# A change to a kernel

A Trainium2 kernel in Tile. Each change is traced through the code before it is run; then its result is given, and at the end why.

## The inputs

The reference program's inputs, by name, type and shape:

~~~text
x: float32 [12500, 256]
src: int32 [200000]
dst: int32 [200000]
edge_weight: float32 [200000]
L0_gnn_W: float32 [2, 4, 256, 32]
L0_gnn_b: float32 [2, 4, 32]
L0_gnn_att: float32 [1, 4, 64]
L0_gnn_scale: float32 [2, 4, 32]
L0_gnn_offset: float32 [2, 4, 32]
L1_gnn_W_msg: float32 [512, 256]
L1_gnn_b_msg: float32 [256]
L1_gnn_W_upd: float32 [512, 256]
L1_gnn_b_upd: float32 [256]
L1_gnn_gamma: float32 [256]
L1_gnn_beta: float32 [256]
~~~

## The kernel

This version passes the check below. Parts that the changes do not touch are left out, as marked.

~~~python
from collections import defaultdict, deque
from contextlib import ExitStack
import concourse.bass as bass
import concourse.tile as tile
from concourse import mybir
from concourse._compat import with_exitstack
import concourse._compat as _compat
def _warn_once_fixed(msg, *args, **kwargs):
    kwargs.pop("level", None)
_compat.warn_once_per_call_stack = _warn_once_fixed
_compat.log.warn_once_per_call_stack = _warn_once_fixed
FT = mybir.dt.float32
FR = mybir.dt.float32r
BF = mybir.dt.bfloat16
I32 = mybir.dt.int32
AF = mybir.ActivationFunctionType
OP = mybir.AluOpType
AX = mybir.AxisListType
P = 128
D = 256
HD = 128
H = 4
GT = 14
# ... lines 24 to 30 stand in the diff
class Side:
    def __init__(self):
        self.due = defaultdict(deque)
        self.step = None
    def add(self, step, *pieces):
        for f in pieces:
            if f is not None:
                self.due[step].append(f)
    def begin(self, step):
        for k in sorted(k for k in self.due if k < step):
            self.run(k)
        self.step = step
    def pump(self):
        q = self.due.get(self.step)
        if q:
            q.popleft()()
    def run(self, step):
        q = self.due.pop(step, None)
        while q:
            q.popleft()()
    def end(self):
        self.run(self.step)
    def drain(self):
        for k in sorted(self.due):
            self.run(k)
@with_exitstack
def kernel_body(
    ctx: ExitStack,
    tc: tile.TileContext,
    x: bass.AP,
    src: bass.AP,
    dst: bass.AP,
    ew: bass.AP,
    w0: bass.AP,
    b0: bass.AP,
    att: bass.AP,
    sc0: bass.AP,
    of0: bass.AP,
    wm: bass.AP,
    bm: bass.AP,
# ... lines 71 to 75 left out
):
    nc = tc.nc
    N = x.shape[0]
    E = src.shape[0]
    NB = -(-N // P)
    NT = -(-E // P)
    GE = GT * P
    NG = -(-E // GE)
    ROWS = NB * P
# ... lines 85 to 89 left out
    fast.enter_context(tc.manual_schedule(engines={eng.PE, eng.Activation, eng.DVE, eng.SP}))
    sync_dep = mybir.DependencyInfo(mybir.DependencyClass.Sync, mybir.DependencyReason.DATA)
    consts = ctx.enter_context(tc.tile_pool(name="consts", bufs=1))
    dram = ctx.enter_context(tc.tile_pool(name="dram", bufs=1, space=bass.MemoryType.DRAM))
    tabs = [dram.tile([ROWS + KS * P, D], FT, name=f"tab{i}") for i in range(NTAB)]
    x1d = dram.tile([ROWS, D], FT, name="x1d")
    pd = dram.tile([ROWS, D], FT, name="pd")
    def bcast_row(ap1d, n):
        return ap1d.rearrange("(o n) -> o n", o=1).to_broadcast([P, n])
    NCH = -(-NT // P)
    srcf = consts.tile([P, NT], FT, name="srcf")
    rel = consts.tile([P, NT], FT, name="rel")
    srci = srcf.bitcast(I32)
    basei = consts.tile([1, NG], I32, name="basei")
    baseB = consts.tile([P, NG], FT, name="baseB")
    baseP = consts.tile([P, NG], FT, name="baseP")
    dcol = consts.tile([P, NG], FT, name="dcol")
    yx = consts.tile([P, NB, D], FT, name="yx")
    atts = consts.tile([P, NB, H], FT, name="atts")
    dpj = consts.tile([P, P], FT, name="dpj")
    ident = consts.tile([P, P], FT, name="ident")
    tri = consts.tile([P, KS * P], FT, name="tri")
    iotac = consts.tile([P, P], FT, name="iotac")
    pcol = consts.tile([P, 1], FT, name="pcol")
    dumpc = consts.tile([P, KS], FT, name="dumpc")
    ones = consts.tile([P, P], FT, name="ones")
    epsh = consts.tile([P, 1], FT, name="epsh")
    epsn = consts.tile([P, 1], FT, name="epsn")
# ... lines 118 to 122 left out
                   allow_small_or_imprecise_dtypes=True)
    nc.gpsimd.iota(dumpc, pattern=[[P, KS]], base=ROWS, channel_multiplier=1,
                   allow_small_or_imprecise_dtypes=True)
    nc.vector.memset(ones, 1.0)
    nc.vector.memset(epsh, EPS_H)
    nc.vector.memset(epsn, EPS_N)
    nc.vector.tensor_single_scalar(ident, dpj, 0.0, op=OP.is_equal)
    nc.vector.memset(tri, 1.0)
    nc.vector.tensor_single_scalar(tri[:, (KS - 1) * P:], dpj, 0.0, op=OP.is_ge)
    w0s = consts.tile([P, 2, 8, 32], FT, name="w0s")
    b0b = consts.tile([P, D], FT, name="b0b")
# ... lines 134 to 139 stand in the diff
            nc.scalar.dma_start(w0s[:, c], w0v[:, c])
        nc.scalar.dma_start(b0b, bcast_row(b0.rearrange("o h k -> (o h k)"), D))
        for o in range(2):
            nc.scalar.dma_start(atb[:, o], att[0:1, :, o * 32:(o + 1) * 32].to_broadcast([P, H, 32]))
        nc.scalar.dma_start(scb, bcast_row(sc0.rearrange("o h k -> (o h k)"), D))
        nc.scalar.dma_start(ofb, bcast_row(of0.rearrange("o h k -> (o h k)"), D))
    def base_reg(g):
        return nc.sync.value_load(basei[0:1, g:g + 1], min_val=0, max_val=N - P)
    with ExitStack() as l0:
        dcp = l0.enter_context(tc.tile_pool(name="dcp", bufs=1))
        meta = l0.enter_context(tc.tile_pool(name="meta", bufs=2))
        xin = l0.enter_context(tc.tile_pool(name="xin", bufs=3))
        feat = l0.enter_context(tc.tile_pool(name="feat", bufs=2))
        oh = l0.enter_context(tc.tile_pool(name="oh", bufs=2))
# ... lines 154 to 160 stand in the diff
        topc = dcp.tile([1, NG], FT, name="topc")
        nc.gpsimd.iota(topc, pattern=[[P, NG]], base=0, channel_multiplier=0,
                       allow_small_or_imprecise_dtypes=True)
        if NG > 1:
            nc.sync.dma_start(
                brow[:, 0:NG - 1],
                dst[0:(NG - 1) * GE].rearrange("(o g e) -> o g e", o=1, e=GE)[:, :, 0])
        nc.vector.memset(bf, 0.0)
        if NG > 2:
            nc.vector.tensor_scalar(bf[:, 1:NG - 1], brow[:, 1:NG - 1], float(N - P), None, op0=OP.min)
# ... lines 171 to 200 stand in the diff
        xw = {}
        er = {}
        xb = {}
        G = {}
        def load_group(g):
            if g < NG:
                b = base_reg(g)
                xw[g] = xin.tile([P, D], FT, name="xw")
                nc.sync.dma_start(xw[g], x[bass.ds(b, P), :])
            if g < NB:
                xb[g] = xin.tile([P, D], FT, name="xb")
                n = min(P, N - g * P)
                if n < P:
                    nc.vector.memset(xb[g], 0.0)
                nc.sync.dma_start(xb[g][:n], x[g * P:g * P + n, :])
        def feat_tasks(g):
            ww, bb = g < NG, g < NB
# ... lines 218 to 224 left out
            def transposes():
                tp = ps.tile([P, 512], FT, name="tp")
                if ww:
                    for c in range(2):
                        nc.tensor.transpose(tp[:, c * P:(c + 1) * P], xw[g][:, c * P:(c + 1) * P], ident)
                if bb:
                    for c in range(2):
                        nc.tensor.transpose(tp[:, (2 + c) * P:(3 + c) * P], xb[g][:, c * P:(c + 1) * P], ident)
                xT = feat.tile([P, 4, P], FT, name="xT")
                a, z = (0 if ww else 2), (4 if bb else 2)
                nc.scalar.copy(xT[:, a:z].rearrange("p c q -> p (c q)"), tp[:, a * P:z * P])
                st["xT"] = xT
            def offsets():
                nc.vector.tensor_tensor(yx[:, g, :], xb[g], ofb, op=OP.add)
            def project():
                fp = ps.tile([P, D], FT, name="fp", bufs=1)
                for o in range(o0, o1):
                    for c in range(2):
                        nc.tensor.matmul(
                            fp[:, o * HD:(o + 1) * HD], st["xT"][:, (2 + c) if o == 0 else c, :],
# ... lines 245 to 247 left out
            def bias():
                R = feat.tile([P, 2, HD], FT, name="R")
                nc.vector.tensor_tensor(flat(R), st["fp"][:, lo:hi], b0b[:, lo:hi], op=OP.add)
                nc.scalar.activation(flat(R), flat(R), AF.Relu)
                st["R"] = R
# ... lines 253 to 266 left out
            def leaky_n():
                st["an"] = feat.tile([P, H], FT, name="an")
                a = st["a"][:, H:2 * H]
                nc.vector.scalar_tensor_tensor(st["an"], a, 0.2, a, op0=OP.mult, op1=OP.max)
            def leaky_s():
                a = st["a"][:, 0:H]
                nc.vector.scalar_tensor_tensor(atts[:, g, :], a, 0.2, a, op0=OP.mult, op1=OP.max)
            def centre():
                F = feat.tile([P, 3, HD], FT, name="F", bufs=3)
                m = st["m"][:, o0 * H:o1 * H]
                nc.vector.tensor_tensor(heads(F), heads(st["R"]),
                                        m[:, :, None].to_broadcast([P, (o1 - o0) * H, 32]), op=OP.subtract)
                st["F"] = G[g] = F
                if bb:
                    st["q"] = feat.tile([P, HD], FT, name="q", bufs=1)
                    nc.scalar.activation(st["q"], F[:, 0], AF.Square)
            def attend():
                F = st["F"]
                nc.vector.tensor_tensor(F[:, 2].rearrange("p (h k) -> p h k", h=H),
                                        F[:, 1].rearrange("p (h k) -> p h k", h=H),
                                        st["an"][:, :, None].to_broadcast([P, H, 32]), op=OP.mult)
            def var():
                v = st["v"] = feat.tile([P, H], FT, name="v")
                nc.vector.tensor_reduce(v, st["q"].rearrange("p (h k) -> p h k", h=H), AX.X, OP.add)
                nc.scalar.activation(v, v, AF.Sqrt, bias=epsh, scale=1.0 / 32)
            def rstd():
                nc.vector.reciprocal(st["v"], st["v"])
            def norm():
                c = st["F"][:, 0].rearrange("p (h k) -> p h k", h=H)
                nc.vector.tensor_tensor(c, c, st["v"][:, :, None].to_broadcast([P, H, 32]), op=OP.mult)
            def scale():
                c = st["F"][:, 0]
                nc.vector.tensor_tensor(c, c, scb[:, 0:HD], op=OP.mult)
            def put():
                nc.vector.tensor_tensor(yx[:, g, 0:HD], yx[:, g, 0:HD], st["F"][:, 0], op=OP.add)
            def add(work, s):
                w = lambda f: f if ww else None
                k = lambda f: f if bb else None
                work.add(s - 9, transposes)
                work.add(s - 7, project)
                work.add(s - 5, bias, k(offsets))
                work.add(s - 4, att_mult, mean_sum, w(lambda: rel_group(g)))
                work.add(s - 3, att_sum, mean, centre)
# ... lines 310 to 316 stand in the diff
        nc.vector.tensor_scalar(baseP, baseB, pcol, None, op0=OP.add)
# ... lines 318 to 335 stand in the diff
        for g in range(NG):
            j = k = 0
            first[g] = len(steps)
            while j < ntile[g]:
                n = min(SUP[k], ntile[g] - j)
# ... lines 341 to 346 stand in the diff
        inflight = [[] for _ in range(NTAB)]
        def widths(s):
            g, j, n = steps[s]
            return [nrows(g * GT + j + i) for i in range(n)]
        def stage_row(s):
            g, j, n = steps[s]
            e0 = (g * GT + j) * P
            w = min(n * P, E - e0)
            rp = oh.tile([P, KS * P], I32, name="rp", bufs=3)
            nc.sync.dma_start(rp[:, :w], bcast_row(src[e0:e0 + w], w))
            rps[s] = rp
        def stage_sl(s):
            g, j, n = steps[s]
            t0 = g * GT + j
            w = widths(s)
            rp = rps.pop(s)
            o = oh.tile([P, KS, P], FT, name="o")
            sl = oh.tile([P, off[KS]], FT, name="sl")
            cn = oh.tile([P, KS], FT, name="cn")
            ix = oh.tile([P, KS], I32, name="ix", bufs=4)
            for i in reversed(range(n)):
                t, r, c = t0 + i, w[i], i * P + w[i]
                m0 = (KS - 1 - i) * P
                nc.vector.tensor_scalar(o[:r, i], iotac[:r], rel[:r, t:t + 1], adjc[:r, t:t + 1],
                                        op0=OP.is_equal, op1=OP.mult)
                work.pump()
                nc.vector.scalar_tensor_tensor(sl[:r, off[i]:off[i] + c], rp[:r, :c], srcf[:r, t:t + 1],
                                               tri[:r, m0:m0 + c], op0=OP.is_equal, op1=OP.mult,
# ... lines 375 to 377 left out
            for r, a, z in parts:
                if z > a:
                    nc.vector.scalar_tensor_tensor(cn[:r, a:z], cn[:r, a:z], 1.5, dumpc[:r, a:z],
                                                   op0=OP.is_gt, op1=OP.mult)
                    work.pump()
                    nc.vector.tensor_tensor(ix[:r, a:z], cn[:r, a:z], srcf[:r, t0 + a:t0 + z], op=OP.max)
            st[s] = (o, sl, ix)
        def stage_m(s):
            g, j, n = steps[s]
            w = widths(s)
            o, sl, ix = st[s]
            mp = ps.tile([P, KS * P], FT, name="mp")
            for i in reversed(range(n)):
                r, c = w[i], i * P + w[i]
                nc.tensor.matmul(mp[:, :c], o[:r, i], sl[:r, off[i]:off[i] + c],
                                 start=(i == n - 1), stop=(i == 0))
            M = oh.tile([P, KS * P], FT, name="M")
            c = (n - 1) * P + w[-1]
            nc.scalar.copy(M[:, :c], mp[:, :c])
            st[s] = (M, ix)
        def stage_b(s):
            g, j, n = steps[s]
            w = widths(s)
            M, ix = st.pop(s)
            Gw = G[g][:, 1:3].rearrange("p o k -> p (o k)")
            tab = 0 if s < LEAD else s % NTAB
            before, now = inflight[tab], []
            for i0 in range(0, n, 2):
                m = min(2, n - i0)
                op = ps.tile([P, 2, D], FT, name="op")
# ... lines 408 to 411 left out
                if w[i0 + m - 1] == P:
                    nc.scalar.copy(ms[:, :m], op[:, :m])
                else:
                    for i in range(m):
                        nc.scalar.copy(ms[:w[i0 + i], i], op[:w[i0 + i], i])
                for i in range(m):
                    r = w[i0 + i]
                    ins = nc.gpsimd.indirect_dma_start(
                        out=tabs[tab][:, :],
                        out_offset=bass.IndirectOffsetOnAxis(ap=ix[:r, i0 + i:i0 + i + 1], axis=0),
                        in_=ms[:r, i], in_offset=None, compute_op=OP.add).ins
                    for p in now:
                        tc.declare_no_dep(ins, p, reason="the rows of a run are distinct")
                    for p in before:
                        tc.add_manual_dep(ins, p.name, sync_dep, reason="the run before it on this table")
                    now.append(ins)
# ... lines 428 to 433 stand in the diff
            feat_tasks(g)(work, s)
        for s in range(last + 1):
            if s + 2 < last:
                stage_row(s + 2)
            work.begin(s)
            if s < last:
                stage_sl(s)
                stage_m(s)
            if s >= 1:
# ... lines 443 to 465 stand in the diff
        ps = bar.enter_context(tc.tile_pool(name="ps1", bufs=3, space=bass.MemoryType.PSUM))
        nbat = -(-NB // BB)
        S = {}
        nc.vector.tensor_copy(srci, srcf)
        def bload(q):
            b = q * BB
            n = min(BB, NB - b)
            S[q] = sp.tile([P, BB, D], FT, name="S")
            for i in range(NTAB):
                v = tabs[i][b * P:(b + n) * P, :].rearrange("(b p) w -> p b w", p=P)
# ... lines 476 to 481 left out
        bs = {}
        def span(q):
            b = q * BB
            return b, min(BB, NB - b)
        def heads_a(q):
            b, n = span(q)
            A = bw.tile([P, BB, HD], FT, name="A", bufs=3)
            Q = bw.tile([P, BB, HD], FT, name="Q")
            nc.vector.tensor_tensor(A[:, :n].rearrange("p b (h k) -> p b h k", h=H),
                                    S[q][:, :n, 0:HD].rearrange("p b (h k) -> p b h k", h=H),
                                    atts[:, b:b + n, :, None].to_broadcast([P, n, H, 32]), op=OP.mult)
            nc.vector.tensor_tensor(A[:, :n], A[:, :n], S[q][:, :n, HD:D], op=OP.add)
            nc.scalar.activation(Q[:, :n], A[:, :n], AF.Square)
            bs[q] = {"A": A, "Q": Q}
        def heads_b(q):
            b, n = span(q)
            v = bw.tile([P, BB * H], FT, name="v")
            nc.vector.tensor_reduce(v[:, :n * H], bs[q]["Q"][:, :n].rearrange("p b (h k) -> p (b h) k", h=H),
                                    AX.X, OP.add)
            nc.scalar.activation(v[:, :n * H], v[:, :n * H], AF.Sqrt, bias=epsh, scale=1.0 / 32)
            bs[q]["v"] = v
        def heads_c(q):
            b, n = span(q)
            A, v = bs[q]["A"], bs[q]["v"]
            A3 = A[:, :n].rearrange("p b (h k) -> p (b h) k", h=H)
            nc.vector.reciprocal(v[:, :n * H], v[:, :n * H])
# ... lines 508 to 533 stand in the diff
            for c in range(2):
                nc.tensor.transpose(tp[:, c * P:(c + 1) * P], yx[:, b, c * P:(c + 1) * P], ident)
# ... lines 536 to 550 stand in the diff
                                  pts[q][:, :n])
        def proj(i):
            if 0 <= i < NB:
                proj_t(i)
            if 0 <= i - 2 < NB:
                proj_m(i - 2)
            if 0 <= i - 4 < NB:
# ... lines 558 to 565 stand in the diff
                heads_b(q - 1)
# ... lines 567 to 633 stand in the diff
            def total():
                aggs[g] = wk.tile([P, D], FT, name="ag")
                nc.scalar.copy(aggs[g], agg.pop(g))
            def shift():
                if g + 1 < NG:
                    se = wk.tile([P, P], FT, name="se")
                    nc.vector.tensor_scalar(se, dpj, dcol[:, g:g + 1], None, op0=OP.is_equal)
                    Q[g]["se"] = se
            def transposes():
                tp = ps.tile([P, D], FT, name="tp", bufs=1)
                for i in range(2):
                    nc.tensor.transpose(tp[:, c[i]], aggs[g][:, c[i]], ident)
                st["aT"] = wk.tile([P, D], FT, name="aT")
                nc.scalar.copy(st["aT"], tp)
            def upd(i):
                def f():
                    if i == 0:
                        st["up"] = ps.tile([P, D], FT, name="up", bufs=1)
                    a = Q[g]["xT"] if i < 2 else st["aT"]
                    nc.tensor.matmul(st["up"], a[:, c[i % 2]], wus[:, i, :], start=(i == 0), stop=(i == 3))
                return f
            def bias():
                st["h"] = wk.tile([P, D], FT, name="h")
                nc.vector.tensor_tensor(st["h"], st["up"], bub, op=OP.add)
                nc.scalar.activation(st["h"], st["h"], AF.Relu)
            def stats():
                st["bst"] = wk.tile([P, 6], FT, name="bst")
                nc.vector.bn_stats(st["bst"], st["h"])
            def aggr():
                st["mv"] = wk.tile([P, 2], FT, name="mv")
                st["rs"] = wk.tile([P, 1], FT, name="rs")
                nc.vector.bn_aggr(st["mv"], st["bst"])
                nc.scalar.activation(st["rs"], st["mv"][:, 1:2], AF.Sqrt, bias=epsn, scale=1.0)
            def recip():
                nc.vector.reciprocal(st["rs"], st["rs"])
            def apply(name):
                def f():
                    nm = wk.tile([P, 1], FT, name="nm")
                    nc.vector.scalar_tensor_tensor(nm, st["mv"][:, 0:1], -1.0, st["rs"], op0=OP.mult, op1=OP.mult)
                    y = st["h"] if name == "h" else wk.tile([P, D], FT, name=name)
                    nc.scalar.activation(y, st["h"], AF.Identity, bias=nm, scale=st["rs"])
                    st[name] = y
# ... lines 676 to 678 left out
            def store():
                nc.sync.dma_start(out[bass.ds(breg[g], P), :], st["o"])
            def add(work, s):
                work.add(s, total, shift)
                work.add(s + 1, transposes)
                for i in range(4):
                    work.add(s + 3 + i, upd(i))
                work.add(s + 7, bias)
                work.add(s + 8, stats, aggr)
                work.add(s + 9, recip, apply("h"), elem(gab, OP.mult))
                work.add(s + 10, elem(beb, OP.add))
                work.add(s + 11, elem(xw[g], OP.add))
                work.add(s + 12, stats, aggr)
                work.add(s + 13, recip, apply("o"))
                work.add(s + 14, store)
            return add
        steps = []
        first = {}
        npair = GT // 2
        for g in range(NG):
            first[g] = len(steps)
            for j in range(0, ntile[g], 2):
                steps.append((g, j, min(2, ntile[g] - j), j // 2))
        last = len(steps)
        gb = {}
        st = {}
        def gather(s):
            g, j, n, k = steps[s]
            gb[s] = gat.tile([P, 2, D], FT, name="gb")
            for i in range(n):
                t = g * GT + j + i
                r = nrows(t)
                nc.gpsimd.indirect_dma_start(
                    out=gb[s][:r, i], out_offset=None, in_=pd[:, :],
                    in_offset=bass.IndirectOffsetOnAxis(ap=srci[:r, t:t + 1], axis=0))
        def full(s):
# ... lines 715 to 727 stand in the diff
                if s % 2:
                    nc.vector.tensor_tensor(o, iotac[:, None, :].to_broadcast([P, 2, P]),
                                            rel[:, t0:t0 + 2, None].to_broadcast([P, 2, P]), op=OP.is_equal)
                else:
                    for i in range(n):
                        nc.scalar.activation(o[:, i], iotac, AF.Square, bias=rel[:, t0 + i:t0 + i + 1], scale=-1.0)
                    nc.scalar.activation(o, o, AF.Relu, bias=ones[:, 0:1], scale=-1.0)
            else:
                for i in range(n):
                    r = nrows(t0 + i)
                    nc.vector.tensor_scalar(o[:r, i], iotac[:r], rel[:r, t0 + i:t0 + i + 1], None, op0=OP.is_equal)
            qp = ps.tile([P, 2, D], FT, name="qp")
            for i in range(n):
                r = nrows(t0 + i)
                for k, q in enumerate(Q[g]["hl"]):
                    nc.tensor.matmul(qp[:r, i], oT[:, i * P:i * P + r], q, start=(k == 0), stop=(k == 1))
            work.pump()
            st[s] = (o, qp)
        def stage_b(s):
            g, j, n, k = steps[s]
            o, qp = st[s]
            z = gb[s]
            if full(s):
                nc.vector.tensor_tensor(z, qp, z, op=OP.add)
                work.pump()
                nc.scalar.activation(z, z, AF.Relu)
            else:
                for i in range(n):
                    r = nrows(g * GT + j + i)
                    nc.vector.tensor_tensor(z[:r, i], qp[:r, i], z[:r, i], op=OP.add)
                    nc.scalar.activation(z[:r, i], z[:r, i], AF.Relu)
            work.pump()
        def stage_c(s):
            g, j, n, k = steps[s]
            o, qp = st.pop(s)
            z = gb.pop(s)
            if j == 0:
                agg[g] = ps.tile([P, D], FT, name="agg")
            for i in range(n):
                r = nrows(g * GT + j + i)
                lastmm = g == 0 and j + i == ntile[g] - 1
                nc.tensor.matmul(agg[g], o[:r, i], z[:r, i], start=(j == 0 and i == 0), stop=lastmm)
            work.pump()
            if j + n == ntile[g]:
                if g > 0:
# ... lines 773 to 794 stand in the diff
                stage_b(s - 1)
                if s - 1 + GA < last:
                    gather(s - 1 + GA)
            if s >= 2:
                stage_c(s - 2)
            work.end()
        work.drain()
    flag = consts.tile([1, 1], I32, name="flag")
    with ExitStack() as fl:
        fp = fl.enter_context(tc.tile_pool(name="fl", bufs=1))
        ps = fl.enter_context(tc.tile_pool(name="psf", bufs=1, space=bass.MemoryType.PSUM))
        bad = fp.tile([P, 4], FT, name="bad")
        ext = fp.tile([P, 8], FT, name="ext")
        tail = E % P
        nf = E // P
        nc.vector.memset(ext, 0.0)
        views = [(rel[:, :nf], P, 127.0), (dcol, P, 128.0)]
        if tail:
            views.append((rel[:tail, nf:NT], tail, 127.0))
        nc.vector.memset(bad, 0.0)
        for i, (v, r, top) in enumerate(views):
# ... lines 816 to 822 left out
        pf = ps.tile([1, 1], FT, name="pf")
        nc.tensor.matmul(pf, bad[:, 3:4], ones[:, 0:1], start=True, stop=True)
# ... lines 825 to 827 left out
    with tc.If(rv > 0):
        slow_path(tc, x, src, dst, ew, out, dict(
            w0=w0s.rearrange("p c a k -> p c (a k)"), b0=b0b, att=atb.rearrange("p o h k -> p (o h k)"),
            sc=scb, of=ofb, wm=wms, bm=bmb, wu=wus, bu=bub, ga=gab, be=beb, ident=ident, tri=tri[:, (KS - 1) * P:],
            pcol=pcol, epsh=epsh, epsn=epsn))
def slow_path(tc, x, src, dst, ew, out, c):
    nc = tc.nc
    N, E = x.shape[0], src.shape[0]
    rn = max(r for r in range(1, P + 1) if N % r == 0)
    re = max(r for r in range(1, P + 1) if E % r == 0)
    with ExitStack() as ctx:
        dram = ctx.enter_context(tc.tile_pool(name="sdram", bufs=1, space=bass.MemoryType.DRAM))
        sb = ctx.enter_context(tc.tile_pool(name="ssb", bufs=1))
        ps = ctx.enter_context(tc.tile_pool(name="sps", bufs=1, space=bass.MemoryType.PSUM))
        table = lambda name, w, extra=0: dram.tile([N + extra, w], FT, name=name)
        gt, st, yt, at = table("s_g", D), table("s_sum", D, P), table("s_y", D), table("s_att", H)
        x1t, pt, qt, aggt = table("s_x1", D), table("s_p", D), table("s_q", D), table("s_agg", D, P)
        zero = sb.tile([P, D], FT, name="szero")
# ... lines 846 to 856 left out
        def transposed(t, r, name):
            tT = sb.tile([P, 2, r], FT, name=name)
            for i in range(2):
                tp = ps.tile([P, r], FT, name="stp")
                nc.tensor.transpose(tp, t[:, i * P:(i + 1) * P], c["ident"][:r, :r])
# ... lines 862 to 886 left out
        def norm(t, r, name):
            bst, mv, o = tile_(r, 6, name + "s"), tile_(r, 2, name + "a"), tile_(r, D, name)
# ... lines 889 to 916 left out
        with tc.For_i(0, N, rn) as i:
# ... lines 918 to 922 left out
            xT = transposed(xt, r, "sxT")
# ... lines 924 to 938 left out
            nc.vector.tensor_tensor(xt, xt, c["of"][:r], op=OP.add)
# ... lines 940 to 947 left out
        with tc.For_i(0, N, rn) as i:
            r, row = rn, bass.ds(i, rn)
            t, y, a = tile_(r, D, "st"), tile_(r, D, "sy"), tile_(r, H, "sat")
# ... lines 951 to 959 left out
            xT = transposed(x1, r, "sxT1")
# ... lines 961 to 964 left out
            nc.vector.tensor_tensor(q, product([(xT[:, k, :], c["wm"][:, 2 + k, :]) for k in range(2)], r, "sqp"),
                                    c["bm"][:r], op=OP.add)
# ... lines 967 to 973 left out
        with tc.For_i(0, N, rn) as i:
# ... lines 975 to 978 left out
            xT, aT = transposed(x1, r, "sxT2"), transposed(a, r, "saT")
            h = tile_(r, D, "sh")
            nc.vector.tensor_tensor(h, product([(xT[:, k, :], c["wu"][:, k, :]) for k in range(2)]
                                               + [(aT[:, k, :], c["wu"][:, 2 + k, :]) for k in range(2)], r, "su"),
                                    c["bu"][:r], op=OP.add)
            nc.scalar.activation(h, h, AF.Relu)
            y = norm(h, r, "shl")
            nc.vector.tensor_tensor(y, y, c["ga"][:r], op=OP.mult)
            nc.vector.tensor_tensor(y, y, c["be"][:r], op=OP.add)
# ... lines 988 to 992 left out
def kernel(**inputs):
# ... lines 994 to 1000 left out
    for name in _INS:
        a = _np.ascontiguousarray(inputs[name])
        arrays[f"in_{name}_dram"] = a
        args.append(nc.dram_tensor(f"in_{name}_dram", a.shape, _mybir.dt.from_np(a.dtype), kind="ExternalInput").ap())
    shape = inputs["x"].shape
    args.append(nc.dram_tensor("out_0_dram", shape, _mybir.dt.float32, kind="ExternalOutput").ap())
# ... lines 1007 to 1010 left out
~~~

## The check

Each version is built for the chip and then run in the instruction-level simulator with its race detector on. The run must end, and the outputs must be finite and agree with the reference within bounds. A version can fail by a data race, a semaphore race, a deadlock, NaN or inf, wrong values, a read of memory that it has not written, or a refusal by the build. The simulator fills memory that was never written with NaN and refuses most reads of bytes that still belong to an earlier tile. Tile gives a tile its slot at its first write; tiles of one tag take their slots in the order in which the code first writes them, while other ready work may be reordered; a deadlock over slots is found when the kernel is built.

## Change 1, to the kernel above

~~~diff
--- before.py
+++ after.py
@@ -24,7 +24,7 @@
 NTAB = 2
 SUP = (3, 3, 3, 3, 2)
 KS = max(SUP)
-LEAD = 2
+LEAD = 8
 BB = 4
 EPS_H = 1e-9
 EPS_N = 1e-5
@@ -134,6 +134,11 @@
     atb = consts.tile([P, 2, H, 32], FT, name="atb")
     scb = consts.tile([P, D], FT, name="scb")
     ofb = consts.tile([P, D], FT, name="ofb")
+    wmc = consts.tile([P, 2, D], FT, name="wmc")
+    wmr = []
+    mvs = consts.tile([P, NB, 2], FT, name="mvs")
+    rsd = consts.tile([P, NB], FT, name="rsd")
+    nmr = consts.tile([P, NB], FT, name="nmr")
     def load_l0_consts():
         w0v = w0.rearrange("o h (c p) k -> p c (o h) k", p=P)
         for c in range(2):
@@ -154,7 +159,7 @@
         msgp = l0.enter_context(tc.tile_pool(name="msgp", bufs=5))
         ps = l0.enter_context(tc.tile_pool(name="ps0", bufs=2, space=bass.MemoryType.PSUM))
         adjc = dcp.tile([P, NT], FT, name="adjc")
-        zero = dcp.tile([P, 4 * D], FT, name="zero")
+        zero = consts.tile([P, 4, D], FT, name="zero", tag="zw").rearrange("p c n -> p (c n)")
         nc.gpsimd.memset(zero, 0.0)
         brow = dcp.tile([1, NG], I32, name="brow")
         bf = dcp.tile([1, NG], FT, name="bf")
@@ -171,30 +176,33 @@
             nc.vector.tensor_tensor(bf[:, 1:NG - 1], bf[:, 1:NG - 1], topc[:, 1:NG - 1], op=OP.min)
         nc.vector.memset(bf[:, NG - 1:NG], float(N - P))
         nc.vector.tensor_copy(basei, bf)
-        def meta_chunk(c):
+        raw = {}
+        def meta_span(c):
             t0 = c * P
             nt = min(P, NT - t0)
-            full = min(nt, E // P - t0)
-            tail = E - (t0 + full) * P if full < nt else 0
-            pt = ps.tile([P, 512], FT, name="tp")
+            return t0, nt, min(nt, E // P - t0)
+        def meta_load(c):
+            t0, nt, full = meta_span(c)
+            raw[c] = []
             for i, ap in enumerate((src, dst, ew)):
                 r = meta.tile([P, P], ap.dtype, name=f"mr{i}")
-                if tail:
+                if full < nt:
                     nc.vector.memset(r[:nt], 0)
-                nc.sync.dma_start(r[:full], ap[t0 * P:(t0 + full) * P].rearrange("(r q) -> r q", q=P))
-                if tail:
-                    nc.sync.dma_start(r[full:nt, :tail],
+                if full:
+                    nc.sync.dma_start(r[:full], ap[t0 * P:(t0 + full) * P].rearrange("(r q) -> r q", q=P))
+                if full < nt:
+                    nc.sync.dma_start(r[full:nt, :E % P],
                                       ap[(t0 + full) * P:E].rearrange("(o q) -> o q", o=1))
-                if i < 2:
-                    f = meta.tile([P, P], FT, name=f"mf{i}")
-                    nc.vector.tensor_copy(f[:nt], r[:nt])
-                else:
-                    f = r
-                nc.tensor.transpose(pt[:, i * P:i * P + nt], f[:nt], ident[:nt, :nt])
-            sl = slice(t0, t0 + nt)
-            nc.vector.tensor_copy(srcf[:, sl], pt[:, 0:nt])
-            nc.vector.tensor_copy(rel[:, sl], pt[:, P:P + nt])
-            nc.vector.tensor_copy(adjc[:, sl], pt[:, 2 * P:2 * P + nt])
+                raw[c].append(r)
+        def meta_part(c, i):
+            t0, nt, full = meta_span(c)
+            f = r = raw[c][i]
+            if i < 2:
+                f = meta.tile([P, P], FT, name=f"mf{i}", bufs=1)
+                nc.vector.tensor_copy(f[:nt], r[:nt])
+            pt = ps.tile([P, 512], FT, name="tp")
+            nc.tensor.transpose(pt[:, :nt], f[:nt], ident[:nt, :nt])
+            nc.vector.tensor_copy((srcf, rel, adjc)[i][:, t0:t0 + nt], pt[:, :nt])
         def rel_group(g):
             sl = slice(g * GT, g * GT + ntile[g])
             nc.vector.tensor_scalar(rel[:, sl], rel[:, sl], baseB[:, g:g + 1], None, op0=OP.subtract)
@@ -310,7 +318,18 @@
                 work.add(s - 2, w(leaky_n), k(leaky_s), w(attend), k(var))
                 work.add(s - 1, k(rstd), k(norm), k(scale), k(put))
             return add
-        meta_chunk(0)
+        def zero_table(i, engine):
+            n = ROWS + KS * P
+            tv = tabs[i].rearrange("(p r) w -> p (r w)", p=P)
+            w = (n // P) * D
+            return [lambda k=k, z=min(4 * D, w - k): engine.dma_start(tv[:, k:k + z], zero[:, :z])
+                    for k in range(0, w, 4 * D)]
+        meta_load(0)
+        load_l0_consts()
+        for f in zero_table(0, nc.scalar):
+            f()
+        for i in range(3):
+            meta_part(0, i)
         bp = ps.tile([P, D], FT, name="fp", bufs=1)
         nc.tensor.matmul(bp[:, :NG], ones[0:1, :], bf, start=True, stop=True)
         nc.vector.tensor_copy(baseB, bp[:, :NG])
@@ -318,18 +337,6 @@
         nc.vector.memset(dcol, 0.0)
         if NG > 1:
             nc.vector.tensor_tensor(dcol[:, 0:NG - 1], baseB[:, 1:NG], baseB[:, 0:NG - 1], op=OP.subtract)
-        load_l0_consts()
-        for c in range(1, NCH):
-            meta_chunk(c)
-        def zero_table(i):
-            n = ROWS + KS * P
-            tv = tabs[i].rearrange("(p r) w -> p (r w)", p=P)
-            w = (n // P) * D
-            for k in range(0, w, 4 * D):
-                z = min(4 * D, w - k)
-                nc.sync.dma_start(tv[:, k:k + z], zero[:, :z])
-        for i in range(NTAB):
-            zero_table(i)
         work = Side()
         steps = []
         first = {}
@@ -341,6 +348,16 @@
                 steps.append((g, j, n))
                 j, k = j + n, k + 1
         last = len(steps)
+        def load_proj():
+            wmr.append(consts.tile([P, 4, D], FT, name="wms", tag="zw"))
+            nc.sync.dma_start(wmr[0], wm.rearrange("(c p) n -> p c n", p=P))
+        def centre_proj():
+            cs = ps.tile([P, 512], FT, name="tp")[:, :D]
+            for c in range(2):
+                nc.tensor.matmul(cs, ones, wmr[0][:, c, :], start=(c == 0), stop=(c == 1))
+            for c in range(2):
+                nc.vector.scalar_tensor_tensor(wmc[:, c, :], cs, -1.0 / D, wmr[0][:, c, :],
+                                               op0=OP.mult, op1=OP.add)
         off = [P * i * (i + 1) // 2 for i in range(KS + 1)]
         st = {}
         rps = {}
@@ -428,6 +445,16 @@
             inflight[tab] = now
         for s in range(min(2, last)):
             stage_row(s)
+        zeros = zero_table(1, nc.sync)
+        for k, f in enumerate(zeros):
+            work.add(k * LEAD // len(zeros), f)
+        work.add(LEAD, load_proj)
+        work.add(LEAD + 6, centre_proj)
+        for c in range(1, NCH):
+            s = max(0, c * P // 3 - 60) + 2 * c
+            work.add(s, lambda c=c: meta_load(c))
+            for i in range(3):
+                work.add(s + 4 + i, lambda c=c, i=i: meta_part(c, i))
         for g in range(max(NG, NB)):
             s = first[g] if g < NG else last + 8 + 5 * (g - NG)
             work.add(s - 14, lambda g=g: load_group(g))
@@ -443,23 +470,65 @@
                 stage_b(s - 1)
             work.end()
         work.drain()
-    rows = ctx.enter_context(tc.tile_pool(name="rows", bufs=3))
     late = ctx.enter_context(tc.tile_pool(name="late", bufs=1))
-    wms = late.tile([P, 4, D], FT, name="wms")
     wus = late.tile([P, 4, D], FT, name="wus")
     bmb = late.tile([P, D], FT, name="bmb")
     bub = late.tile([P, D], FT, name="bub")
     gab = late.tile([P, D], FT, name="gab")
     beb = late.tile([P, D], FT, name="beb")
-    nc.scalar.dma_start(wms, wm.rearrange("(c p) n -> p c n", p=P))
-    nc.scalar.dma_start(wus, wu.rearrange("(c p) n -> p c n", p=P))
-    for t, a in ((bmb, bm), (bub, bu), (gab, ga), (beb, be)):
-        nc.scalar.dma_start(t, bcast_row(a, D))
-    def load_rows(g, ap):
-        n = min(GE, E - g * GE)
-        t = rows.tile([P, GE], I32, name="erow")
-        nc.sync.dma_start(t[:, :n], bcast_row(ap[g * GE:g * GE + n], n))
-        return t
+    wms = wmr[0]
+    xin = ctx.enter_context(tc.tile_pool(name="xin1", bufs=4))
+    wk = ctx.enter_context(tc.tile_pool(name="wk", bufs=2))
+    def load_l1_consts():
+        nc.scalar.dma_start(wus, wu.rearrange("(c p) n -> p c n", p=P))
+        for t, a in ((bmb, bm), (bub, bu), (gab, ga), (beb, be)):
+            nc.scalar.dma_start(t, bcast_row(a, D))
+    def store_x1(b):
+        t = wk.tile([P, D], FT, name="x1b", bufs=3)
+        nc.scalar.activation(t, yx[:, b, :], AF.Identity, bias=nmr[:, b:b + 1], scale=rsd[:, b:b + 1])
+        nc.sync.dma_start(x1d[b * P:(b + 1) * P, :], t)
+    xw = {}
+    er = {}
+    Q = {}
+    agg = {}
+    aggs = {}
+    breg = {}
+    def load_group(g):
+        breg[g] = base_reg(g)
+        xw[g] = xin.tile([P, D], FT, name="xw")
+        nc.sync.dma_start(xw[g], x1d[bass.ds(breg[g], P), :])
+    def prep(g, ps, b1):
+        st = {}
+        c = [slice(0, P), slice(P, D)]
+        def transposes():
+            tp = ps.tile([P, D], FT, name="tp", bufs=b1)
+            for i in range(2):
+                nc.tensor.transpose(tp[:, c[i]], xw[g][:, c[i]], ident)
+            xT = wk.tile([P, D], FT, name="xT", bufs=3)
+            nc.scalar.copy(xT, tp)
+            Q[g] = {"xT": xT}
+        def mm0():
+            st["qp"] = ps.tile([P, D], FT, name="qm", bufs=b1 + (b1 > 1))
+            nc.tensor.matmul(st["qp"], Q[g]["xT"][:, c[0]], wms[:, 2, :], start=True, stop=False)
+        def mm1():
+            nc.tensor.matmul(st["qp"], Q[g]["xT"][:, c[1]], wms[:, 3, :], start=False, stop=True)
+        def bias():
+            st["qf"] = wk.tile([P, D], FT, name="qf", bufs=1)
+            nc.vector.tensor_tensor(st["qf"], st["qp"], bmb, op=OP.add)
+        def high():
+            st["qh"] = wk.tile([P, D], FR, name="qh")
+            nc.vector.tensor_copy(st["qh"], st["qf"])
+        def low():
+            ql = wk.tile([P, D], FR, name="ql")
+            nc.vector.tensor_tensor(ql, st["qf"], st["qh"].bitcast(FT), op=OP.subtract)
+            Q[g]["hl"] = (st["qh"], ql)
+        def add(work, s):
+            work.add(s, transposes)
+            work.add(s + 1, mm0)
+            work.add(s + 2, mm1)
+            work.add(s + 3, bias)
+            work.add(s + 4, high, low)
+        return add
     with ExitStack() as bar:
         sp = bar.enter_context(tc.tile_pool(name="sp", bufs=3))
         bw = bar.enter_context(tc.tile_pool(name="bw", bufs=2))
@@ -508,26 +577,19 @@
             nc.vector.tensor_tensor(A3, A3, v[:, :n * H, None].to_broadcast([P, n * H, 32]), op=OP.mult)
             nc.gpsimd.tensor_tensor(A[:, :n], A[:, :n], scb[:, None, HD:D].to_broadcast([P, n, HD]), op=OP.mult)
             nc.gpsimd.tensor_tensor(yx[:, b:b + n, HD:D], yx[:, b:b + n, HD:D], A[:, :n], op=OP.add)
-        def norm_a(q):
+        def stats(q):
             b, n = span(q)
             bst = bw.tile([P, BB, 6], FT, name="bst")
-            mv = bw.tile([P, BB, 2], FT, name="mv")
-            rs = bw.tile([P, BB], FT, name="rs")
             for i in range(n):
                 nc.vector.bn_stats(bst[:, i], yx[:, b + i, :])
             for i in range(n):
-                nc.vector.bn_aggr(mv[:, i], bst[:, i])
-            nc.scalar.activation(rs[:, :n], mv[:, :n, 1], AF.Sqrt, bias=epsn, scale=1.0)
-            bs[q]["mv"], bs[q]["rs"] = mv, rs
-        def norm_b(q):
+                nc.vector.bn_aggr(mvs[:, b + i], bst[:, i])
+            nc.scalar.activation(rsd[:, b:b + n], mvs[:, b:b + n, 1], AF.Sqrt, bias=epsn, scale=1.0)
+        def rstd(q):
             b, n = span(q)
-            mv, rs = bs[q]["mv"], bs[q]["rs"]
-            nm = bw.tile([P, BB], FT, name="nm")
-            nc.vector.reciprocal(rs[:, :n], rs[:, :n])
-            nc.vector.scalar_tensor_tensor(nm[:, :n], mv[:, :n, 0], -1.0, rs[:, :n], op0=OP.mult, op1=OP.mult)
-            for i in range(n):
-                nc.scalar.activation(yx[:, b + i, :], yx[:, b + i, :], AF.Identity,
-                                     bias=nm[:, i:i + 1], scale=rs[:, i:i + 1])
+            nc.vector.reciprocal(rsd[:, b:b + n], rsd[:, b:b + n])
+            nc.vector.scalar_tensor_tensor(nmr[:, b:b + n], mvs[:, b:b + n, 0], -1.0, rsd[:, b:b + n],
+                                           op0=OP.mult, op1=OP.mult)
         xTs, pts, pps = {}, {}, {}
         def proj_t(b):
             tp = ps.tile([P, D], FT, name="tp")
@@ -536,15 +598,15 @@
             xTs[b] = bw.tile([P, 2, P], FT, name="xT", bufs=4)
             nc.scalar.copy(xTs[b].rearrange("p c q -> p (c q)"), tp)
         def proj_m(b):
-            pp = ps.tile([P, D], FT, name="pp")
+            pp = ps.tile([P, D], FT, name="qm", bufs=4)
             for c in range(2):
-                nc.tensor.matmul(pp, xTs[b][:, c, :], wms[:, c, :], start=(c == 0), stop=(c == 1))
+                nc.tensor.matmul(pp, xTs[b][:, c, :], wmc[:, c, :], start=(c == 0), stop=(c == 1))
             pps[b] = pp
         def proj_s(b):
             q, i = b // BB, b % BB
             if i == 0:
                 pts[q] = bw.tile([P, BB, D], FT, name="pt")
-            nc.scalar.copy(pts[q][:, i], pps.pop(b))
+            nc.scalar.activation(pts[q][:, i], pps.pop(b), AF.Copy, scale=rsd[:, b:b + 1])
             if i == BB - 1 or b == NB - 1:
                 n = i + 1
                 nc.sync.dma_start(pd[q * BB * P:(q * BB + n) * P, :].rearrange("(b p) w -> p b w", p=P),
@@ -558,8 +620,18 @@
                 proj_s(i - 4)
         for q in range(min(3, nbat)):
             bload(q)
+        load_l1_consts()
+        early = Side()
+        for b in range(min(5, NB)):
+            early.add(8 + b // 2, lambda b=b: store_x1(b))
+        for g in range(min(2, NG)):
+            early.add(13 + g, lambda g=g: load_group(g))
+            prep(g, ps, 3)(early, 15 + 5 * g)
+        if NG > 2:
+            early.add(16, lambda: load_group(2))
         ok = lambda q: 0 <= q < nbat
         for q in range(nbat + 5):
+            early.begin(q)
             if ok(q):
                 heads_a(q)
             if ok(q - 1):
@@ -567,67 +639,22 @@
             pieces = list(range((q - 4) * BB, (q - 3) * BB)) if q < nbat + 4 else list(range(nbat * BB, NB + 4))
             for i in pieces[:2]:
                 proj(i)
-            if ok(q - 2):
-                norm_a(q - 2)
+            if ok(q - 3):
+                stats(q - 3)
             if ok(q - 1):
                 heads_c(q - 1)
-            if ok(q - 2):
-                norm_b(q - 2)
+            if ok(q - 3):
+                rstd(q - 3)
             for i in pieces[2:]:
                 proj(i)
             if ok(q + 3):
                 bload(q + 3)
+            early.end()
+        early.drain()
     with ExitStack() as l1:
-        xin = l1.enter_context(tc.tile_pool(name="xin1", bufs=4))
         gat = l1.enter_context(tc.tile_pool(name="gat", bufs=7))
         oh = l1.enter_context(tc.tile_pool(name="oh1", bufs=3))
-        wk = l1.enter_context(tc.tile_pool(name="wk", bufs=2))
         ps = l1.enter_context(tc.tile_pool(name="ps2", bufs=2, space=bass.MemoryType.PSUM))
-        def store_x1(b):
-            nc.sync.dma_start(x1d[b * P:(b + 1) * P, :], yx[:, b, :])
-        xw = {}
-        er = {}
-        Q = {}
-        agg = {}
-        aggs = {}
-        breg = {}
-        def load_group(g):
-            breg[g] = base_reg(g)
-            xw[g] = xin.tile([P, D], FT, name="xw")
-            nc.sync.dma_start(xw[g], x1d[bass.ds(breg[g], P), :])
-            er[g] = load_rows(g, dst)
-        def prep(g):
-            st = {}
-            c = [slice(0, P), slice(P, D)]
-            def transposes():
-                tp = ps.tile([P, D], FT, name="tp", bufs=1)
-                for i in range(2):
-                    nc.tensor.transpose(tp[:, c[i]], xw[g][:, c[i]], ident)
-                xT = wk.tile([P, D], FT, name="xT", bufs=3)
-                nc.scalar.copy(xT, tp)
-                Q[g] = {"xT": xT}
-            def mm0():
-                st["qp"] = ps.tile([P, D], FT, name="qm", bufs=1)
-                nc.tensor.matmul(st["qp"], Q[g]["xT"][:, c[0]], wms[:, 2, :], start=True, stop=False)
-            def mm1():
-                nc.tensor.matmul(st["qp"], Q[g]["xT"][:, c[1]], wms[:, 3, :], start=False, stop=True)
-            def bias():
-                st["qf"] = wk.tile([P, D], FT, name="qf", bufs=1)
-                nc.vector.tensor_tensor(st["qf"], st["qp"], bmb, op=OP.add)
-            def high():
-                st["qh"] = wk.tile([P, D], FR, name="qh")
-                nc.vector.tensor_copy(st["qh"], st["qf"])
-            def low():
-                ql = wk.tile([P, D], FR, name="ql")
-                nc.vector.tensor_tensor(ql, st["qf"], st["qh"].bitcast(FT), op=OP.subtract)
-                Q[g]["hl"] = (st["qh"], ql)
-            def add(work, s):
-                work.add(s, transposes)
-                work.add(s + 1, mm0)
-                work.add(s + 2, mm1)
-                work.add(s + 3, bias)
-                work.add(s + 4, high, low)
-            return add
         def finish(g):
             st = {}
             c = [slice(0, P), slice(P, D)]
@@ -715,13 +742,20 @@
             g, j, n, k = steps[s]
             return n == 2 and nrows(g * GT + j + 1) == P
         work = Side()
+        drow = {}
+        def stage_row(s):
+            g, j, n, k = steps[s]
+            e0 = (g * GT + j) * P
+            w = min(n * P, E - e0)
+            drow[s] = oh.tile([P, 2 * P], I32, name="dr", bufs=4)
+            nc.sync.dma_start(drow[s][:, :w], bcast_row(dst[e0:e0 + w], w))
         def stage_a(s):
             g, j, n, k = steps[s]
             t0 = g * GT + j
             nr = sum(nrows(t0 + i) for i in range(n))
             oT = oh.tile([P, 2 * P], FR, name="oT")
             o = oh.tile([P, 2, P], FT, name="o")
-            nc.vector.tensor_scalar(oT[:, :nr], er[g][:, j * P:j * P + nr], baseP[:, g:g + 1], None,
+            nc.vector.tensor_scalar(oT[:, :nr], drow.pop(s)[:, :nr], baseP[:, g:g + 1], None,
                                     op0=OP.is_equal)
             work.pump()
             if full(s):
@@ -773,22 +807,20 @@
                     nc.tensor.matmul(agg[g], Q[g - 1]["se"], aggs[g - 1], start=False, stop=True)
                 finish(g)(work, s + 2)
                 if g + 2 < NG:
-                    prep(g + 2)(work, s + 2)
+                    prep(g + 2, ps, 1)(work, s + 2)
                 if g + 3 < NG:
                     load_group(g + 3)
                 if g + 5 < NB:
-                    store_x1(g + 5)
-        for b in range(min(5, NB)):
-            store_x1(b)
-        for g in range(min(3, NG)):
-            load_group(g)
-        for g in range(min(2, NG)):
-            prep(g)(work, 5 * g - 10)
+                    work.add(s + 4, lambda: store_x1(g + 5))
         GA = 4
         for s in range(min(GA, last)):
             gather(s)
+        for s in range(min(3, last)):
+            stage_row(s)
         for s in range(last + 2):
             work.begin(s)
+            if s + 3 < last:
+                stage_row(s + 3)
             if s < last:
                 stage_a(s)
             if 1 <= s <= last:
~~~

### Trace

1. Hunks in order, without judgement.
 - `LEAD` goes 2→8.
 - consts gain `wmc`, `wmr`, `mvs`, `rsd`, `nmr`.
 - `zero` moves to consts under tag "zw".
 - `meta_chunk` is split into `meta_load` and `meta_part`, with `mf` at bufs=1.
 - `zero_table(0)` is issued on ACT and `zero_table(1)` is spread over steps on SP.
 - `load_proj` and `centre_proj` are new; the first uses tag "zw", the second PSUM tag "tp".
 - `rows` is removed. `xin1` and `wk` become outer pools. `store_x1`, `load_group` and `prep` are hoisted.
 - `norm_a`/`norm_b` become `stats`/`rstd` and no longer normalise `yx`.
 - `proj_m` uses `wmc` and tag "qm" at bufs=4; `proj_s` scales by `rsd`.
 - An `early` Side is added in the barrier phase.
 - Layer 1 reads `drow` (tag "dr", 4 slots) instead of `er`, and later `store_x1` calls are deferred.

2. Can `wms` overwrite `zero` while it is still being read, or wait for ever on it? Both are [P,4,D] fp32, 4096 bytes, in one slot. Readers of `zero` are the ACT DMAs issued at setup and the pieces at `k * LEAD // len(zeros)`, whose keys are 0 to 7. `work.add(LEAD, load_proj)` has key 8, and `begin`, `end` and `drain` all run keys in ascending order. So every reader is traced before the first write of `wms`; the write waits on DMAs already ahead of it. No later line names `zero`.

3. Is table 1 zero before the first add? `tab = 0 if s < LEAD else s % NTAB`: steps 0 to 8 use table 0, step 9 is first on table 1, and `stage_b(9)` runs in iteration 10. All zeroing pieces ran by the end of iteration 7, and the DRAM tile orders write before add. In table 0 each run takes `before = inflight[0]`, the preceding step's adds: step 8 waits on 7, and step 10 on 8. Accumulating DMAs on the same bytes need the earlier completion, as the Trainium skill's DMA page says; the Sync manual dep gives it.

4. Metadata arriving late? Chunk 1: s = max(0,42-60)+2 = 2, parts at 6, 7, 8. Tile 128 belongs to group 9, first step 45, `rel_group` at 41. Chunk 2: load 29, parts 33-35; tile 256 is in group 18, first 90, `rel_group` 86. In general, parts end near 44.7c-54 and use starts near 45.7c-9, so the margin grows. Buffers: `mr` has two slots and chunk 2 loads at 29, long after chunk 1's parts at 8. A tail chunk with full=0 skips the empty DMA, and `E % P` is the tail width. Each part consumes its `tp` bank at once.

5. Is the centred projection the same mathematics? `nc.tensor.matmul(cs, ones, wmr[0][:, c, :]...)` over c=0,1 gives the column sum of the first 256 rows on each partition. `wmc` = W - colsum/256. Raw y times `wmc` equals y·W - mean·colsum, and times `rsd` it is the projected normalised row. The operand rule holds: one PSUM input `cs`, one SBUF input, and an immediate. `wmc` is written at step 14 or in `drain`, before `proj_m`.

6. Are `rsd` and `nmr` written before use? For batch k: `heads_c` at q=k+1, `stats` and `rstd` at q=k+3, `proj` pieces from q=k+4, `proj_s` later. `store_x1(0..4)` have keys 8, 8, 9, 9, 10; batches 0 and 1 have statistics at 3 and 4. If the loop ends sooner, `drain` keeps the order. `yx` now stays raw; printed readers of its finished rows are `proj_t`, `stats` and `store_x1`, and all expect that. `AF.Copy` with a per-partition `scale`: the ScalarE page allows a [P,1] scale pointer on activation; a builder check specific to Copy is not shown.

7. PSUM. In ps1, "tp" is 3 and "qm" is 4 (`b1 + (b1 > 1)` with b1=3, matching `bufs=4`), together 7 banks of 8. In ps2, tp 1, qm 1, up 1, qp 2, agg 2 make 7.

8. Deadlock on "qm"? `mm0` of group 0 runs at the end of q=16, `mm1` at 17, `bias` at 18. Between them four `proj_m` come in q=17. PE is in program order, so a `proj_m` waiting for the prep slot would sit before `mm1` and cycle. Tile allocates from a free pool, not by fixed rotation. In `proj(i)`, `proj_m(i-2)` precedes `proj_s(i-4)`, so live products are i-2, i-3, i-4: three. Three plus prep's one is four. Group 1 holds its slot only at 21-23, after group 0's release at 18. It fits exactly, with no slack; under strict rotation it would not.

9. Loads of x1. Base of group g is at most 128g, so it needs up to block g. `load_group(0)`, `(1)`, `(2)` have keys 13, 14, 16, after stores 0 to 4. Later, finishing g loads g+3 and queues `store_x1(g+5)` at s+4. `stage_c(s)` runs in iteration s+2, so the store comes two iterations on, well within the next group's seven steps. When group 4 is loaded (finish of 1), block 5 is already stored. The lambda takes `g` from its own call frame, so late binding does no harm. The last group's base N-P needs block NB-1; the deferral stays inside one group, so that margin does not shrink.

10. `drow`: steps 0, 1, 2 are preloaded, and iteration s loads s+3 before `stage_a(s)` pops s. That is four live rows in four slots. Step s+3's slot came from s-1, already consumed. Width `min(n*P, E-e0)` equals `nr`; address (g*GT+j)*P matches the former `g*GE + j*P`.

11. wk tags after hoisting: `xT` 3, `qh`/`ql` 2, `x1b` 3. Prep of 0 and 1 fills two of each; prep 2 takes the third `xT` slot, and writes `qh`/`ql` after group 0's last use of them. `xw` has four slots for 0 to 3, and group 4 waits on `finish(0)`'s read at s+11 of the work list. That piece is traced after load 4: `finish(0)` is added with base stage_c step+2, so s+11 lands 11 iterations after finish(0), while load 4 comes at 7. A correction is needed: a DMA on SP waiting for a slot blocks SP only, but the slot's reader is traced later. The load's own first reader is `prep(4)`, queued at finish(2), iteration +14, after the +11 read. SP meanwhile would hold `stage_row` DMAs behind load 4, needed by `stage_a` after +7+3 iterations. Is that a cycle? Live `xw` at finish(1): 0, 1, 2, 3, and 4 needs a fifth. `finish(g)(work, s + 2)` has s two behind the iteration, so its base is the current iteration T; `elem(xw[0])` is at T+11. Load 4 is at T+7 on SP. Rows prefetched by then cover up to step T+10; `begin(T+7)` precedes `stage_row(T+10)`, and `stage_c` comes after it. The next row, T+11, is issued behind load 4. `stage_a(T+11)` pops that row; its DVE `oT` compare precedes the first `work.pump()`, which is where key T+11 pieces run. So the DVE compare at T+11 waits for row T+11, which waits on SP behind load 4, which waits for `elem(xw[0])` after that compare: a cycle. In the old code `load_rows` gave the whole group's rows ahead (three slots), so SP blocking did not starve `stage_a`.

12. Does the cycle hold in detail? `work.begin(T+11)` runs only keys below T+11, so the elem at key T+11 is not ahead of `stage_a`. At T+10 key pieces finish before. `transposes` in prep also reads `xw[0]`, but early. The slot release needs the last reader, `elem(xw[g], OP.add)` at `s + 11`. SP is in `manual_schedule`, so code order binds there. Count of steps per group: npair = 7, with GT=14. Finish of g=0 at stage_c step 6, iteration 8, T=8. Finish(1) at step 13, iteration 15: load 4. Rows issued: iteration 15 issues row 18 before `stage_c`. Iteration 16 issues row 19 behind load 4. The elem is at key 19. `stage_a(19)` reads row 19 first. The cycle closes, by exactly one step, if `xw` takes its slot only on that read's completion and NG>4.

13. Weighing: steps 2 to 10 close. Step 12 gives a cycle SP load 4 → DVE elem → DVE compare → SP row 19, on every schedule that keeps SP and DVE in code order. The left-out `elem` body is not seen, though its argument `xw[g]` is plain. Forecast: deadlock over the `xw` slot. The main doubt is an unseen line freeing `xw[0]` sooner.

Verdict before the run: it deadlocks (chance of passing: 15 in 100).

### Result

The version deadlocked.

~~~text
DeadlockException: Deadlock detected!
Tile xw_28317 (needed by I-28318, InstDMACopy from kernel.py::499) is waiting for a slot of tag 'xw' (without tag= or offset=, a tile's tag is its name) of pool 'xin1' (bufs=4); all of that tag's slots are held by xw_26916, xw_26992, xw_27140, xw_28110.
Tile gb_28504 (needed by I-28507, InstDMACopy from kernel.py::738) is waiting for a slot of tag 'gb' (without tag= or offset=, a tile's tag is its name) of pool 'gat' (bufs=7); all of that tag's slots are held by gb_28273, gb_28298, gb_28356, gb_28385, gb_28417, gb_28445, gb_28476.
If the tiles on a line above must be live at the same time, raise bufs= for their tag or give some of them another tag.
  line 1039, in kernel: with _tile.TileContext(nc) as tc:
~~~

## Trying a fix

Steps 11 and 12 found it. `xw_28317` is the load of group 4; the four holders `xw_26916`, `xw_26992`, `xw_27140` and `xw_28110` are groups 0 to 3 in pool `xin1` (bufs=4). `gb_28504` starves behind it. A fifth slot keeps the early prefetch.

~~~diff
--- before.py
+++ after.py
@@ -478,5 +478,5 @@
     beb = late.tile([P, D], FT, name="beb")
     wms = wmr[0]
-    xin = ctx.enter_context(tc.tile_pool(name="xin1", bufs=4))
+    xin = ctx.enter_context(tc.tile_pool(name="xin1", bufs=5))
     wk = ctx.enter_context(tc.tile_pool(name="wk", bufs=2))
     def load_l1_consts():
~~~

Load 4 at iteration 15 takes the free fifth slot, so SP goes on to row 19. Load 5 comes at iteration 22, after `elem(xw[0])` at 19; each later load likewise follows its slot's last reader by three iterations. The `dr` and `gb` counts hold. The slot costs 1 KiB per partition while the barrier pools are open, and left-out allocations leave the SBUF total uncertain. A value fault hidden by the deadlock is the other risk. Chance of passing: 77 in 100.

The patched version passed the check.

The pass confirms that a fifth `xw` slot cures the fault for the check and that the pools still fit; the patched version was not run on a chip. The pass does not show which engine runs `elem`, and the slot count rests on that left-out body. The patch adds no order and gives up only 1 KiB per partition. By the trace, placing `load_group(g + 3)` after key `s + 11` of the group before would be another mend; it was not tried.

## Why change 1 failed

The rule comes from the code: on a queue kept in code order, the last reader of a slot must not stand behind anything that a load waiting for that slot holds up. The kernel before had the same `bufs=4`, but its `load_rows` fetched a whole group's `dst` ahead, so a stalled load starved no current compare. The per-step `stage_row` took that cover away.

On a chip. The build stops while the instructions are being ordered, so no program exists and nothing reaches a chip.

The trace in hindsight. The trace's forecast was right. Steps 11 and 12 decided it, and they hold. Steps 11 to 13 rested on the left-out body of `elem`; placing it on DVE was a guess. The patched version keeps the code behind the doubts of steps 8 (four `qm` slots, no slack) and 6 (`AF.Copy` with a pointer scale), and its pass settles both for the check.

To carry over. When loads are added or split up on a queue kept in code order, as here from whole groups to steps, find every slot-waiting load on that queue and check that its slot's last reader does not wait, through data or engine order, for anything issued behind that load.
